# A change to a kernel

A Trainium2 kernel in Tile for eight cores. Each change is traced through the code before it is run; then its result is given, and at the end why.

## The inputs

From the reference program:

~~~python
kernel_name = 'mk_conv_preact_d4_conv_nchw16_r4_77368a'
~~~

The reference program's inputs, by name, type and shape, before any split over the cores:

~~~text
x: bfloat16 [8, 16, 128, 128]
L0_conv_w_experts: bfloat16 [3, 16, 16, 3, 3]
L0_conv_bias: bfloat16 [16]
L0_conv_fc_w: bfloat16 [3, 16]
L0_conv_fc_b: bfloat16 [3]
L1_conv_weight: bfloat16 [16, 1, 3, 3]
L3_conv_w1: bfloat16 [64, 128]
L3_conv_w2: bfloat16 [64, 64]
L3_conv_w3: bfloat16 [64, 64]
L3_conv_w4: bfloat16 [64, 64]
L3_conv_w5: bfloat16 [64, 64]
~~~

## The kernel

This version passes the check below.

~~~python
import numpy as np
import concourse.bass as bass
from concourse import mybir
from concourse.libnrt import PhysicalAddress, get_dma_mask_from_physical, logical_to_physical_core_id
from concourse.mybir import AluOpType as A, ActivationFunctionType as F
BF = mybir.dt.bfloat16
F32 = mybir.dt.float32
WP = 132
def input_shard_spec():
    return {"x": (("core_a", "core_b", "hbm"), None, None, None)}
def _bf16(a):
    return np.ascontiguousarray(a.astype(mybir.dt.np(BF)))
def _consts():
    p = np.arange(128)
    j, c = p // 16, p % 16
    same_c = (c[:, None] == c[None, :]).astype(np.float32)
    gm = ((c[:, None] // 2) == (c[None, :] // 2)).astype(np.float32) / 16.0
    dj = j[:, None] - j[None, :]
    ident = np.eye(128, dtype=np.float32)
    pz = np.arange(96)
    tz, cz, gz = pz // 48, (pz % 48) // 3, pz % 3
    ph = np.zeros((128, 96), np.float32)
    ph[cz, pz] = 1.0
    mk = np.zeros((128, 3, 8), np.float32)
    for dy in range(3):
        for jp in range(8):
            mk[:, dy, jp] = (j == jp + dy - 1)
    dc = (c[:, None] == np.arange(16)[None, :]).astype(np.float32)
    mh = np.zeros((128, 128), np.float32)
    mh[pz, np.where(tz == 1, 7, 0) * 16 + cz] = 1.0
    sel = np.zeros((128, 16), np.float32)
    row = np.arange(64)
    sel[row, (row // 32) * 8 + row % 8] = 1.0
    gs = (p[:, None] // 8 == np.arange(16)[None, :]).astype(np.float32)
    biga = np.concatenate([ident, gm, ph, same_c], 1)
    big = np.concatenate([mh, same_c * (dj >= 0), same_c * (dj <= 0), mk.reshape(128, 24), dc, sel, gs], 1)
    rd = np.zeros((16, 8, 128), np.float32)
    rb = np.zeros((16, 8, 128), np.float32)
    rh = np.zeros((16, 6, 96), np.float32)
    for d in range(8):
        rd[c, d, p] = (j == d)
        rb[c, d, p] = np.abs(j - d) <= 1
    for t in range(2):
        for g in range(3):
            rh[cz, 3 * t + g, pz] = (tz == t) & (gz == g)
    small = np.concatenate([rd.reshape(16, -1), rh.reshape(16, -1), rb.reshape(16, -1)], 1)
    h = np.arange(128)
    cnt1 = np.minimum(h + 8, 127) - np.maximum(h - 8, 0) + 1
    hh = 8 * np.arange(16)[None, :] + j[:, None]
    cnt = cnt1[hh][:, :, None] * cnt1[None, None, :] / 289.0
    return dict(biga=_bf16(biga), big=_bf16(big), small=_bf16(small), cnt=_bf16(cnt.reshape(128, 2048)))
def _flat(t):
    return t.rearrange("p a b -> p (a b)")
def _shift3(ap, off, n):
    f = _flat(ap)
    return bass.AP(f.tensor, f.offset + off, [list(f.ap[0]), [1, 3], [1, n]])
def kernel(tc, ins, outs):
    nc = tc.nc
    cdata = _consts()
    K = {k: nc.inline_tensor(v, name="k_" + k) for k, v in cdata.items()}
    out = outs[0]
    xi = ins["x"][0]
    V, S, T, G, Q = nc.vector, nc.scalar, nc.tensor, nc.gpsimd, nc.sync
    with (
        tc.sbuf_pool(name="cst", bufs=1) as cp,
        tc.sbuf_pool(name="act", bufs=1) as ap,
        tc.sbuf_pool(name="sm", bufs=1) as sp,
        tc.sbuf_pool(name="mlp", bufs=3) as mp,
        tc.manual_schedule(),
    ):
        def cst(name, shape, dt=BF):
            return cp.tile(shape, dt, name="c_" + name)
        def small(name, n=1, dt=F32):
            return sp.tile([128, n], dt, name=name)
        XR = ap.tile([128, 16, 128], BF, name="XR")
        X0 = ap.tile([128, 16, WP], BF, name="X0")
        ZS = ap.tile([32, 16, WP], BF, name="ZS")
        ZX = ap.tile([96, 16, WP], BF, name="ZX")
        E0 = cst("e0", [16, 3, 16, 9])
        CA = cst("ca", [128, cdata["biga"].shape[1]])
        C16 = cst("c16", [16, cdata["small"].shape[1]])
        CB = cst("cb", [128, cdata["big"].shape[1]])
        SW = cst("sw", [16, 13])
        fcb = cst("fcb", [128, 3])
        w1n = cst("w1n", [64, 128])
        WN = [cst(f"wn{l}", [64, 2, 64]) for l in (2, 3, 4)]
        w5n = cst("w5n", [64, 2, 64])
        CNT = cst("cnt", [128, 16, 128])
        Q.dma_start(out=XR[:], in_=xi.rearrange("c (r j) w -> j c r w", j=8))
        w_e = ins["L0_conv_w_experts"]
        S.dma_start(out=E0[:], in_=w_e[:, :, :, :, :].rearrange("n o c a b -> c n o (a b)"))
        S.dma_start(out=C16[:], in_=K["small"][:, :])
        S.dma_start(out=CA[:], in_=K["biga"][:, :])
        S.dma_start(out=CB[:], in_=K["big"][:, :])
        xr = xi.rearrange("c (r j) w -> c r j w", j=8)
        Q.dma_start(out=ZS[0:16, 1:16, 2:130], in_=xr[:, 0:15, 7, :])
        Q.dma_start(out=ZS[16:32, 0:15, 2:130], in_=xr[:, 1:16, 0, :])
        Q.dma_start(out=ZS[0:16, 0:1, 2:130], in_=xi[:, 1:2, :])
        Q.dma_start(out=ZS[16:32, 15:16, 2:130], in_=xi[:, 126:127, :])
        G.dma_start(out=SW[:, 0:3], in_=ins["L0_conv_fc_w"][:, :].rearrange("n c -> c n"))
        G.dma_start(out=SW[:, 3:4], in_=ins["L0_conv_bias"][:, None])
        G.dma_start(out=SW[:, 4:13], in_=ins["L1_conv_weight"][:, :, :, :].rearrange("c one a b -> c (one a b)"))
        G.dma_start(out=fcb[:], in_=ins["L0_conv_fc_b"][None, :].broadcast_to([128, 3]))
        G.dma_start(out=w1n[:], in_=ins["L3_conv_w1"][:, :])
        for wn, l in zip(WN, (2, 3, 4)):
            G.dma_start(out=wn[:], in_=ins[f"L3_conv_w{l}"][:, :].unsqueeze(1).broadcast_to([64, 2, 64]))
        G.dma_start(out=w5n[:], in_=ins["L3_conv_w5"][:, :].unsqueeze(1).broadcast_to([64, 2, 64]))
        G.dma_start(out=CNT[:], in_=K["cnt"][:, :].rearrange("p (r w) -> p r w", r=16))
        def cut(t, pos, n):
            pos[0] += n
            return t[:, pos[0] - n:pos[0]]
        pa_, pb_ = [0], [0]
        ID, gmb, phb, SC = cut(CA, pa_, 128), cut(CA, pa_, 128), cut(CA, pa_, 96), cut(CA, pa_, 128)
        MHL, VP, VN = cut(CB, pb_, 128), cut(CB, pb_, 128), cut(CB, pb_, 128)
        MK = cut(CB, pb_, 24).rearrange("p (a b) -> p a b", a=3)
        DC, SEL, GS = cut(CB, pb_, 16), cut(CB, pb_, 16), cut(CB, pb_, 16)
        VB = (VP, SC, VN)
        RD = C16[:, 0:1024].rearrange("c (d p) -> c d p", d=8)
        RH = C16[:, 1024:1600].rearrange("c (d p) -> c d p", d=6)
        RB = C16[:, 1600:2624].rearrange("c (d p) -> c d p", d=8)
        HZ = cst("hz", [128, 640])
        V.memset(HZ[:], 0.0)
        warm = small("warm", 2)
        V.memset(warm[:], 0.0)
        S.activation(warm[:, 0:1], warm[:, 1:2], F.Exp)
        mhalf = small("mhalf", 2)
        V.memset(mhalf[:, 0:1], -0.5)
        V.memset(mhalf[:, 1:2], 0.5)
        ones = cst("ones", [128, 128], F32)
        V.memset(ones[:], 1.0)
        onec = cst("onec", [128, 1])
        V.memset(onec[:], 1.0)
        EPS = small("EPS", 3)
        V.memset(EPS[:, 0:2], 0.0)
        V.memset(EPS[:, 2:3], 1e-5)
        Y = ap.tile([128, 16, WP], BF, name="Y")
        ZY = ap.tile([96, 16, WP], BF, name="ZY")
        X1 = ap.tile([128, 16, 128], BF, name="X1")
        X2 = ap.tile([128, 18, 144], BF, name="X2")
        X3 = ap.tile([128, 16, 128], BF, name="X3")
        H = ap.tile([128, 18, 128], BF, name="H")
        XN = ap.tile([128, 16, WP], BF, name="XN")
        H3 = ap.tile([128, 18, 128], BF, name="H3")
        WH0 = cst("wh0", [96, 8, 16])
        A1 = cst("a1", [128, 4, 128])
        C1 = cst("c1", [128, 4, 128])
        P1 = cst("p1", [128, 2, 128])
        W5 = cst("w5", [128, 2, 2, 64])
        V.memset(ZS[:, :, 0:2], 0.0)
        V.memset(ZS[:, :, 130:132], 0.0)
        V.memset(WH0[:], 0.0)
        V.memset(Y[:, :, 0:2], 0.0)
        V.memset(Y[:, :, 130:132], 0.0)
        V.memset(ZY[:], 0.0)
        V.memset(X2[:, :, 0:8], 0.0)
        V.memset(X2[:, :, 136:144], 0.0)
        V.memset(X2[:, 0:18:17, 8:136], 0.0)
        for t in (H, H3):
            V.memset(t[:, 0:18:17, :], 0.0)
        V.memset(XN[:, :, 0:2], 0.0)
        V.memset(XN[:, :, 130:132], 0.0)
        V.memset(P1[:], 0.0)
        V.memset(W5[:], 0.0)
        with tc.psum_pool(name="pa", bufs=1) as pa, tc.psum_pool(name="pr", bufs=6) as pr:
            SMP = pa.tile([128, 512], F32, name="SMP")
            SM, PW = SMP[:, 0:128], SMP[:, 128:512]
            DUM = pa.tile([128, 512], F32, name="DUM")
            def acc_tile():
                return pr.tile([128, 512], F32, name="acc")
            def heat(n, w=384):
                for _ in range(n):
                    T.matmul(DUM[:, 0:w], HZ[:, 0:128], HZ[:, 128:128 + w], start=True, stop=True)
            def rows(q):
                return slice(4 * q, 4 * q + 4)
            def stat_pre(bn, mm, bias=None):
                V.bn_aggr(mm[:, 1:3], bn[:].rearrange("p a b -> p (a b)"))
                if bias is not None:
                    V.tensor_scalar(mm[:, 1:2], mm[:, 1:2], bias, None, A.add)
                V.tensor_scalar(mm[:, 0:1], mm[:, 1:2], -1.0, None, A.mult)
                V.scalar_tensor_tensor(mm[:, 2:3], mm[:, 1:2], mm[:, 1:2], mm[:, 2:3], A.mult, A.add)
            def stat_post(ps, tag, eps=True):
                ms, ve = small("ms" + tag, 3), small("ve" + tag)
                if eps:
                    V.tensor_tensor(ms[:], ps, EPS[:], A.add)
                else:
                    V.tensor_copy(ms[:], ps)
                V.scalar_tensor_tensor(ve[:], ms[:, 0:1], ms[:, 1:2], ms[:, 2:3], A.mult, A.add)
                return ms, ve
            def power(ve, tag, k=0):
                rs = small("rs" + tag)
                G.tensor_tensor(rs[:], ve[:], mhalf[:, k:k + 1], A.pow)
                return rs
            ME = cst("me", [128, 3, 3, 8, 16])
            MH = cst("mh", [96, 3, 2, 16])
            EV = E0[:].rearrange("c n o d -> c n d o")
            pj = [acc_tile() for b in range(4)]
            def expand(jp):
                dys = [dy for dy in range(3) if 0 <= jp + dy - 1 < 8]
                o_ap = pj[jp // 3][:, (jp % 3) * 144:(jp % 3) * 144 + 144]
                for i, dy in enumerate(dys):
                    T.matmul(o_ap, RD[:, jp + dy - 1, :], EV[:, :, dy * 3:dy * 3 + 3, :],
                             start=(i == 0), stop=(i == len(dys) - 1))
            def me_copy(b):
                n = min(3, 8 - 3 * b)
                S.copy(ME[:, :, :, 3 * b:3 * b + n, :].rearrange("p n d j o -> p (n d) j o"),
                       pj[b][:, :144 * n].rearrange("p (j m o) -> p m j o", j=n, o=16))
            def x0_copy(q):
                S.copy(X0[:, rows(q), 2:130], XR[:, rows(q), :])
            bn0 = sp.tile([128, 4, 6], F32, name="bn0")
            for q in range(4):
                V.bn_stats(bn0[:, q, :], _flat(XR[:, rows(q), :]))
            x0_copy(0)
            x0_copy(1)
            GMF = cst("gmf", [128, 224], F32)
            S.copy(GMF[:], CA[:, 128:352])
            GM, PH = GMF[:, 0:128], GMF[0:16, 128:224]
            heat(22)
            for jp in range(8):
                expand(jp)
            T.matmul(SM[:, 80:93], SC[0:16, :], SW[:], start=True, stop=True)
            for t in range(2):
                for g in range(3):
                    T.matmul(pj[3][0:96, 48 * t:48 * t + 48], RH[:, 3 * t + g, :], EV[:, :, 6 * t + g, :],
                             start=(g == 0), stop=(g == 2))
            T.matmul(PW[:, 0:64], w1n[:], CA[0:64, 0:64], start=True, stop=True)
            me_copy(0)
            x0_copy(2)
            me_copy(1)
            x0_copy(3)
            G.tensor_copy(X0[:, :, 1:2], XR[:, :, 1:2])
            G.tensor_copy(X0[:, :, 130:131], XR[:, :, 126:127])
            G.tensor_copy(ZS[:, :, 1:2], ZS[:, :, 3:4])
            G.tensor_copy(ZS[:, :, 130:131], ZS[:, :, 128:129])
            Q.dma_start(out=_flat(ZX[:])[:, 1:2111], in_=_shift3(ZS[:], 0, 2110))
            mm0 = small("mm0", 3)
            stat_pre(bn0, mm0)
            T.matmul(SM[:, 0:3], GM, mm0[:], start=True, stop=True)
            fcs = small("fcs", 6)
            S.mul(fcs[:, 0:3], SM[:, 80:83], 0.125)
            S.mul(fcs[:, 3:6], fcb[:], 1.0 / 128.0)
            me_copy(2)
            S.copy(MH[:].rearrange("p n t o -> p t n o"), pj[3][0:96, 0:96].rearrange("p (t n o) -> p t n o", t=2, n=3))
            ms0, ve0 = stat_post(SM[:, 0:3], "0")
            rs0 = power(ve0, "0")
            pool_ = small("pool_")
            V.tensor_tensor(pool_[:], mm0[:, 1:2], ms0[:, 1:2], A.subtract)
            fp = small("fp", 3)
            V.tensor_scalar(fp[:], fcs[:, 0:3], pool_[:], None, A.mult)
            ex = small("ex", 4)
            V.tensor_copy(ex[:, 3:4], ms0[:, 1:2])
            mb = small("mb", 2, BF)
            V.tensor_copy(mb[:, 0:1], ms0[:, 1:2])
            w1T = cst("w1T", [128, 64])
            S.copy(w1T[:], PW[:, 0:64])
            wrep = small("wrep", 13)
            S.copy(wrep[:], SM[:, 80:93])
            b0 = wrep[:, 3:4]
            heat(5)
            fr = small("fr", 3)
            V.scalar_tensor_tensor(fr[:], fp[:], rs0[:], fcs[:, 3:6], A.mult, A.add)
            lg = SM[:, 16:19]
            T.matmul(lg, ones[:], fr[:], start=True, stop=True)
            for t in range(2):
                for g in range(3):
                    T.matmul(PW[0:96, 340:341], RH[:, 3 * t + g, :], SW[:, 4 + 6 * t + g:5 + 6 * t + g],
                             start=(t + g == 0), stop=(t + g == 3))
            T.matmul(PW[0:16, 64:128], GS, w1T[:], start=True, stop=True)
            nm = small("nm")
            V.tensor_reduce(nm[:], lg, mybir.AxisListType.X, A.max, negate=True)
            smx = small("smx")
            S.activation(ex[:, 0:3], lg, F.Exp, bias=nm[:], accum_out=smx[:])
            V.reciprocal(smx[:], smx[:])
            V.tensor_scalar(ex[:, 0:3], ex[:, 0:3], smx[:], rs0[:], A.mult, A.mult)
            w1b = sp.tile([16, 64], BF, name="w1b")
            S.copy(w1b[:], PW[0:16, 64:128])
            w1hf = small("w1hf")
            S.copy(w1hf[0:96, :], PW[0:96, 340:341])
            ac = [acc_tile() for q in range(4)]
            for q in range(4):
                T.matmul(ac[q][:], ID, XR[:, rows(q), :], start=True, stop=False)
            T.matmul(SM[0:96, 24:28], PH, ex[0:16, :], start=True, stop=True)
            W0 = cst("w0", [128, 3, 128])
            exh = sp.tile([96, 4], F32, name="exh")
            def mix(n, dst, src, e):
                if n == 0:
                    V.tensor_scalar(dst, src, e[:, 0:1], None, A.mult)
                else:
                    V.scalar_tensor_tensor(dst, src, e[:, n:n + 1], dst, A.mult, A.add)
            def mix_dx(n, dx):
                mix(n, W0[:, dx, :], ME[:, n, dx].rearrange("p j o -> p (j o)"), ex)
            for n in range(3):
                mix_dx(n, 0)
                mix_dx(n, 1)
            V.tensor_copy(exh[:], SM[0:96, 24:28])
            for n in range(3):
                mix_dx(n, 2)
                mix(n, WH0[:, 0:8:7, :], MH[:, n], exh)
            V.tensor_copy(mb[0:96, 1:2], exh[:, 3:4])
            WHf = _flat(WH0[:])
            bn1 = sp.tile([128, 4, 6], F32, name="bn1")
            bias0 = small("bias0")
            for i in range(3):
                for q in range(4):
                    T.matmul(ac[q][:], W0[:, i, :], X0[:, rows(q), 1 + i:129 + i], start=False, stop=False)
            for q in range(4):
                T.matmul(ac[q][:], WHf, ZX[:, rows(q), 2:130], start=False, stop=True)
                if q == 1:
                    for i in range(3):
                        T.matmul(SM[:, 32:33], W0[:, i, :], mb[:, 0:1], start=(i == 0), stop=False)
                    T.matmul(SM[:, 32:33], WHf, mb[0:96, 1:2], start=False, stop=True)
            V.bn_stats(bn1[:, 0, :], ac[0][:])
            V.scalar_tensor_tensor(bias0[:], SM[:, 32:33], -1.0, b0, A.mult, A.add)
            for q in range(1, 4):
                V.bn_stats(bn1[:, q, :], ac[q][:])
            pA, pC = acc_tile(), acc_tile()
            for d in range(8):
                T.matmul(pA[:, 64 * d:64 * d + 64], RB[:, d, :], w1b[:], start=True, stop=True)
            for d in range(8):
                T.matmul(pC[:, 64 * d:64 * d + 64], RD[:, d, :], w1b[:], start=True, stop=True)
            for i in range(3):
                T.matmul(PW[:, 128 + 64 * i:192 + 64 * i], _flat(WN[i][:]), CA[0:64, 0:64], start=True, stop=True)
            T.matmul(PW[:, 320:336], _flat(w5n[:]), SEL[0:64, :], start=True, stop=True)
            for q in range(4):
                S.activation(_flat(X1[:, rows(q), :]), ac[q][:], F.Identity, bias=bias0[:])
            S.copy(_flat(A1[:]), pA[:])
            E1 = cst("e1", [128, 3, 8], F32)
            e1t = cst("e1t", [128, 3, 8], F32)
            w1s = wrep[:, 4:13].rearrange("p (a b) -> p a b", a=3)
            for dy in range(3):
                tgt = E1 if dy == 0 else e1t
                G.tensor_tensor(tgt[:], MK[:, dy].unsqueeze(1).broadcast_to([128, 3, 8]),
                                w1s[:, dy].unsqueeze(2).broadcast_to([128, 3, 8]), A.mult)
                if dy:
                    G.tensor_tensor(E1[:], E1[:], e1t[:], A.add)
            W1u = cst("w1u", [128, 24, 16])
            G.tensor_tensor(W1u[:], _flat(E1[:]).unsqueeze(2).broadcast_to([128, 24, 16]),
                            DC.unsqueeze(1).broadcast_to([128, 24, 16]), A.mult)
            ac = [acc_tile() for q in range(4)]
            for q in range(4):
                T.matmul(ac[q][:], ID, X1[:, rows(q), :], start=True, stop=False)
            mm1 = small("mm1", 3)
            stat_pre(bn1, mm1, bias0[:])
            T.matmul(SM[:, 40:43], GM, mm1[:], start=True, stop=True)
            ms1, ve1 = stat_post(SM[:, 40:43], "1")
            rs1 = power(ve1, "1")
            heat(5)
            for q in (0, 1, 3):
                S.activation(Y[:, rows(q), 2:130], X1[:, rows(q), :], F.Abs, bias=ms1[:, 0:1])
            ta = mp.tile([128, 4, 128], BF, name="ta")
            V.tensor_scalar(ta[:], X1[:, rows(2), :], ms1[:, 0:1], None, A.add)
            V.scalar_tensor_tensor(Y[:, rows(2), 2:130], ta[:], -1.0, ta[:], A.mult, A.max)
            ZYf = _flat(ZY[:])
            HN = 8 * WP
            Q.dma_start(out=ZYf[0:48, 133:133 + HN - WP - 2], in_=_shift3(Y[112:128], 0, HN - WP - 2))
            Q.dma_start(out=ZYf[48:96, 1:1 + HN - 2], in_=_shift3(Y[0:16], WP, HN - 2))
            S.dma_start(out=ZYf[0:48, HN + 1:2 * HN - 1], in_=_shift3(Y[112:128], HN - WP, HN - 2))
            Q.dma_start(out=ZYf[48:96, HN + 1:2 * HN - WP - 1], in_=_shift3(Y[0:16], HN + WP, HN - WP - 2))
            W1 = cst("w1", [128, 3, 128])
            V.tensor_scalar(_flat(W1[:]), _flat(W1u[:]), rs1[:], None, A.mult)
            T.matmul(SM[0:96, 48:49], PH, rs1[0:16, :], start=True, stop=True)
            rsh = sp.tile([96, 1], F32, name="rsh")
            V.tensor_copy(rsh[:], SM[0:96, 48:49])
            W1H = cst("w1hl", [96, 128])
            V.tensor_scalar(W1H[:], MHL[0:96, :], w1hf[0:96, :], rsh[:], A.mult, A.mult)
            for q in range(4):
                for i in range(3):
                    T.matmul(ac[q][:], W1[:, i, :], Y[:, rows(q), 1 + i:129 + i], start=False, stop=False)
            GK = cst("gk", [128, 128], F32)
            S.mul(_flat(C1[:]), pC[:], -1.0)
            S.copy(P1[:, 0, 0:64], pC[:, 448:512])
            S.copy(P1[:, 1, 64:128], pC[:, 0:64])
            S.mul(GK[:], GM, 1.0 / 2048.0)
            WT = []
            for i in range(3):
                pt = PW[:, 128 + 64 * i:192 + 64 * i]
                wt = cst(f"wt{i}", [128, 2, 64])
                S.copy(wt[:, 0, :], pt)
                S.mul(wt[:, 1, :], pt, -1.0)
                WT.append(wt)
            p5 = PW[:, 320:336]
            for k in range(2):
                for s_i in range(2):
                    for sg in range(2):
                        o = 32 * k + 16 * s_i
                        S.mul(W5[64 * k:64 * k + 64, sg, s_i, o:o + 16], p5[64 * k:64 * k + 64, :], (0.025, -0.025)[sg])
            SQ = small("SQ", 8)
            for q in range(4):
                T.matmul(ac[q][:], W1H[:], ZY[:, rows(q), 2:130], start=False, stop=True)
            s2, s16 = {}, {}
            for q in range(4):
                s2[q] = cst(f"s2{q}", [128, 4, 144])
            junk = mp.tile([128, 512], BF, name="junk")
            def x2(q):
                return X2[:, 1 + 4 * q:5 + 4 * q, :]
            def add2(e, q):
                e.tensor_tensor(s2[q][:, :, 0:142], x2(q)[:, :, 0:142], x2(q)[:, :, 1:143], A.add)
            def widen(q):
                s4 = mp.tile([128, 4, 144], BF, name="s4")
                V.tensor_tensor(s4[:, :, 0:140], s2[q][:, :, 0:140], s2[q][:, :, 2:142], A.add)
                s8 = mp.tile([128, 4, 144], BF, name="s8")
                V.tensor_tensor(s8[:, :, 0:136], s4[:, :, 0:136], s4[:, :, 4:140], A.add)
                V.tensor_tensor(H[:, 1 + 4 * q:5 + 4 * q, :], s8[:, :, 0:128], s8[:, :, 8:136], A.add)
            def evac2(q):
                S.activation(x2(q)[:, :, 8:136], ac[q][:].rearrange("p (a b) -> p a b", a=4), F.Identity,
                             accum_out=SQ[:, 2 * q:2 * q + 1])
            def square(q):
                S.activation(junk[:], ac[q][:], F.Square, accum_out=SQ[:, 2 * q + 1:2 * q + 2])
            evac2(0)
            evac2(1)
            square(0)
            evac2(2)
            square(1)
            evac2(3)
            square(2)
            square(3)
            add2(V, 0)
            widen(0)
            add2(G, 1)
            add2(G, 3)
            widen(1)
            add2(V, 2)
            av = [acc_tile() for q in range(4)]
            def xsum(q):
                for i in range(3):
                    T.matmul(av[q][:], VB[i], X2[:, 4 * q + i:4 * q + i + 4, 16:144], start=(i == 0), stop=False)
            def vsum(q):
                for i in range(3):
                    T.matmul(av[q][:], VB[i], H[:, 4 * q + i:4 * q + i + 4, :], start=False, stop=False)
            def gk(q):
                T.matmul(SM[:, 57:59], GK[:], SQ[:, 2 * q:2 * q + 2], start=(q == 0), stop=(q == 3))
            def wide(q, k, st={}):
                if k == 0:
                    st[q] = mp.tile([128, 4, 144], BF, name="s4"), mp.tile([128, 4, 144], BF, name="s8")
                a4, a8 = st[q]
                if k == 0:
                    V.tensor_tensor(a4[:, :, 0:140], s2[q][:, :, 0:140], s2[q][:, :, 2:142], A.add)
                elif k == 1:
                    V.tensor_tensor(a8[:, :, 0:136], a4[:, :, 0:136], a4[:, :, 4:140], A.add)
                else:
                    V.tensor_tensor(H[:, 1 + 4 * q:5 + 4 * q, :], a8[:, :, 0:128], a8[:, :, 8:136], A.add)
            xsum(0)
            xsum(1)
            gk(0)
            xsum(2)
            gk(1)
            xsum(3)
            vsum(0)
            gk(2)
            gk(3)
            CL = small("CL", 4)
            for i in range(3):
                for hf in range(2):
                    T.matmul(PW[64 * hf:64 * hf + 64, 336 + i:337 + i], WT[i][0:64, 1, :], onec[0:64, :], start=True, stop=True)
            for u in range(2):
                for s_i in range(2):
                    T.matmul(PW[64 * u:64 * u + 64, 339:340], W5[:, 1, s_i, :], onec[:], start=(s_i == 0), stop=(s_i == 1))
            S.copy(CL[:], PW[:, 336:340])
            cl = [CL[:, i:i + 1] for i in range(3)]
            b5 = CL[:, 3:4]
            wide(2, 0)
            wide(2, 1)
            ms2, ve2 = small("ms2", 3), small("ve2")
            DM = cst("dm", [128, 128])
            V.tensor_tensor(ms2[:, 1:3], SM[:, 57:59], EPS[:, 1:3], A.add)
            wide(2, 2)
            V.tensor_scalar(ms2[:, 0:1], ms2[:, 1:2], -1.0, None, A.mult)
            wide(3, 0)
            V.scalar_tensor_tensor(ve2[:], ms2[:, 0:1], ms2[:, 1:2], ms2[:, 2:3], A.mult, A.add)
            sd2 = power(ve2, "2", 1)
            V.tensor_scalar(DM[:], ID, ms2[:, 0:1], 289.0, A.mult, A.mult)
            wide(3, 1)
            wide(3, 2)
            sq, sqf, rq, rq2 = small("sq", 1, BF), small("sqf"), small("rq"), small("rq2")
            V.tensor_scalar(sq[:], sd2[:], 289.0, None, A.mult)
            V.tensor_copy(sqf[:], sq[:])
            DS = cst("ds", [128, 128])
            V.tensor_scalar(DS[:], ID, sqf[:], None, A.mult)
            V.reciprocal(rq[:], sqf[:])
            V.tensor_scalar(rq2[:], rq[:], rq[:], None, A.mult)
            def mpass(q):
                T.matmul(av[q][:], DM[:], CNT[:, rows(q), :], start=False, stop=False)
            def close(q):
                T.matmul(av[q][:], DS[:], X2[:, 1 + 4 * q:5 + 4 * q, 8:136], start=False, stop=True)
            vsum(1)
            for q in range(4):
                mpass(q)
            vsum(2)
            close(0)
            close(1)
            close(2)
            vsum(3)
            close(3)
            bn3 = sp.tile([128, 4, 6], F32, name="bn3")
            for q in range(4):
                V.bn_stats(bn3[:, q, :], av[q][:])
                S.activation(_flat(X3[:, rows(q), :]), av[q][:], F.Copy, scale=rq[:])
            def normalize(q, e=V):
                if e is V:
                    V.tensor_scalar(XN[:, rows(q), 2:130], X3[:, rows(q), :], m3[:], rs3[:], A.add, A.mult)
                else:
                    e.tensor_scalar(XN[:, rows(q), 2:130], X3[:, rows(q), :], rs3[:], nmr[:], A.mult, A.add)
                t3 = mp.tile([128, 4, 128], BF, name="t3")
                e.tensor_tensor(t3[:], XN[:, rows(q), 1:129], XN[:, rows(q), 3:131], A.add)
                e.tensor_tensor(H3[:, 1 + 4 * q:5 + 4 * q, :], t3[:], XN[:, rows(q), 2:130], A.add)
            mm3 = small("mm3", 3)
            stat_pre(bn3, mm3)
            T.matmul(SM[:, 72:75], GM, mm3[:], start=True, stop=True)
            ms3, t3v = stat_post(SM[:, 72:75], "3", False)
            heat(14)
            ve3 = small("ve3b")
            V.tensor_scalar(ve3[:], t3v[:], rq2[:], 1e-5, A.mult, A.add)
            rs3 = power(ve3, "3b")
            m3, nmr = small("m3"), small("nmr")
            V.tensor_scalar(m3[:], ms3[:, 0:1], rq[:], None, A.mult)
            G.tensor_tensor(nmr[:], m3[:], rs3[:], A.mult)
            normalize(0)
        OUT = ap.tile([128, 4, 512], BF, name="OUT")
        GR = [(0, 1), (2, 3), (4, 5), (6,), (7,)]
        box = [nc.dram_tensor(f"box{i}", [8, 16, 2048 * len(g)], BF) for i, g in enumerate(GR)]
        with (
            tc.psum_pool(name="pm", bufs=3) as pm,
            tc.psum_pool(name="po", bufs=2) as po,
            tc.sbuf_pool(name="hh", bufs=1) as hp,
            tc.collective(replica_groups=[list(range(8))], shared_outs=[b[:] for b in box], sems=5) as cc,
        ):
            def send(g):
                us = GR[g]
                q, nj, j0 = us[0] // 2, 4 * len(us), 4 * (us[0] % 2)
                for arm in tc.SwitchCoreId([mybir.EngineType.Pool, mybir.EngineType.SP], n=256):
                    rank = arm.logical % 8
                    root = logical_to_physical_core_id(arm.logical - rank, arm.node_id_4, trn_type="TRN2")
                    pa = PhysicalAddress.from_phys(root)
                    mask = get_dma_mask_from_physical(arm.pa.phys, root)
                    es = [e for e in range(16) if mask >> e & 1]
                    per = len(es) // nj
                    dst = box[g][rank].rearrange("c (r j w) -> j c r w", j=nj, w=128)
                    tr = []
                    for j in range(nj):
                        m = sum(1 << e for e in es[per * j:per * j + per])
                        p0 = 16 * (j0 + j)
                        tr.append(bass.RemoteDMATransfer(
                            dma_engine_mask=m,
                            srcs=[OUT[p0:p0 + 16, q, :].rearrange("p (r w) -> p r w", w=128)],
                            dsts=[bass.Dst(dst[j], rid=pa.rid, pnc=pa.pnc, write_sem=cc.sems[g].sem)]))
                    if rank:
                        cc.remote_dma_fused(tr)
                        continue
                    if g == 0:
                        cc.wait_entry_barrier(synchronizes=[])
                    for k in range(4):
                        Q.dma_start(out=out[0, :, 32 * q + 8 * k + j0:32 * q + 8 * k + j0 + nj, :].rearrange("c j w -> j c w"),
                                    in_=OUT[16 * j0:16 * j0 + 16 * nj, q, 128 * k:128 * k + 128])
                    tot = 0
                    for r in range(1, 8):
                        ph = logical_to_physical_core_id(arm.logical + r, arm.node_id_4, trn_type="TRN2")
                        tot += bin(get_dma_mask_from_physical(ph, root)).count("1") // nj * nj
                    cc.wait_inc(cc.sems[g], tot, acquire=[box[g][:]])
                    ov, bx = out[1:8, :, 32 * q:32 * q + 32, :], box[g][1:8, :, :]
                    if len(us) == 2:
                        Q.dma_start(out=ov.rearrange("a c h w -> (a c) (h w)"), in_=bx.rearrange("a c f -> (a c) f"))
                    else:
                        ov = ov.rearrange("a c (r jj j) w -> (a c) r jj (j w)", jj=2, j=4)[:, :, us[0] % 2, :]
                        Q.dma_start(out=ov, in_=bx.rearrange("a c (r f) -> (a c) r f", r=4))
            HT = [[hp.tile([128, 2, 512], BF, name=f"h{u}{c}") for c in "xme"] for u in range(8)]
            ps_, po_ = {}, {}
            def flat3(u):
                return [_flat(t[:]) for t in HT[u]]
            def step_p(u8, l):
                q, u = u8 // 2, u8 % 2
                ps = ps_[u8] = pm.tile([128, 2, 512], F32, name="ps")
                if l == 0:
                    for k in range(2):
                        jp = 2 * u + k
                        mm = [(C1[:, jp, :], XN[:, 4 * q:4 * q + 4, 2:130]), (A1[:, jp, :], H3[:, 1 + 4 * q:5 + 4 * q, :])]
                        if jp == 0:
                            mm.append((P1[:, 0, :], H3[:, 4 * q:4 * q + 4, :]))
                        if jp == 3:
                            mm.append((P1[:, 1, :], H3[:, 4 * q + 2:4 * q + 6, :]))
                        for i, (w, r) in enumerate(mm):
                            T.matmul(ps[:, k, :], w, r, start=(i == 0), stop=(i == len(mm) - 1))
                else:
                    w = WT[l - 1]
                    for i, (sg, t) in enumerate(zip((0, 1, 0), HT[u8])):
                        for b in range(2):
                            for a in range(2):
                                sl = slice(64 * a, 64 * a + 64)
                                T.matmul(ps[64 * (b ^ a):64 * (b ^ a) + 64, a, :], w[sl, sg, :], t[sl, b ^ a, :],
                                         start=(i == 0), stop=(i == 2))
            def step_v(u8, l, eng):
                xf, src = flat3(u8)[0], _flat(ps_[u8][:])
                if eng == "A" and l == 0:
                    S.copy(xf, src)
                elif eng == "A":
                    S.activation(xf, src, F.Identity, bias=cl[l - 1])
                elif l == 0:
                    V.tensor_copy(xf, src)
                else:
                    V.tensor_scalar(xf, src, cl[l - 1], None, A.add)
            def step_f(g):
                po_[g] = po.tile([128, 512], F32, name="pso")
                n = 0
                for sg, ti in ((0, 0), (1, 1), (0, 2)):
                    for s_i in range(2):
                        for u in GR[g]:
                            T.matmul(po_[g][64 * (u % 2):64 * (u % 2) + 64, :], W5[:, sg, s_i, :], HT[u][ti][:, s_i, :],
                                     start=(n == 0), stop=(n == 5))
                        n += 1
            def step_o(g):
                q, u = GR[g][0] // 2, GR[g][0] % 2
                p = slice(64 * u, 64 * u + 64 * len(GR[g]))
                V.scalar_tensor_tensor(OUT[p, q, :], po_[g][p, :], b5[p, :], _flat(X3[p, rows(q), :]), A.add, A.add)
                send(g)
            POOLQ = (2, 3,)
            order = (
                "P00 N10 P10 V00A M00 P20 V10D E00 P01 V20A M10 P40 V01D E10 M20 P11 M01 E20 V40D P30 E01 V11D P60 "
                "V30A M40 M11 E40 M30 P02 V60D E11 P70 V02D E30 P41 V70A M60 M02 P31 V41D E60 P21 E02 M70 P50 M41 "
                "V21D E70 V31A V50D E41 P12 M21 M50 M31 E21 P03 V12D E31 V03D P32 E50 P61 M12 V32A M03 P51 V61D E12 "
                "P22 M32 P13 E03 M61 V51D E32 V22D P42 E61 M51 V13A P33 M22 V42D E51 P52 M13 E22 M42 V33D P23 E13 "
                "V52D P62 E42 F00 V23A M33 M52 V62D E33 P71 E52 M23 O00 P53 E23 V71D P43 V53A F10 M62 M71 V43D E62 "
                "P63 E71 M53 O10 P72 E53 M43 V72D E43 F20 V63A M72 E72 O20 P73 M63 E63 F30 V73D M73 O30 E73 F40 O40 "
            )
            for q in POOLQ:
                normalize(q, G)
            for step in order.split():
                k, a = step[0], int(step[1])
                if k == "P":
                    step_p(a, int(step[2]))
                elif k == "V":
                    step_v(a, int(step[2]), step[3])
                elif k == "M":
                    xf, mf, ef = flat3(a)
                    V.tensor_scalar(mf, xf, 0.0, None, A.min)
                elif k == "E":
                    xf, mf, ef = flat3(a)
                    S.activation(ef, mf, F.Exp)
                elif k == "N":
                    normalize(a)
                elif k == "F":
                    step_f(a)
                elif k == "O":
                    step_o(a)
~~~

## The check

Each version is built for the chip and then run in the instruction-level simulator with its race detector on. The run must end, and the outputs must be finite and agree with the reference within bounds. A version can fail by a data race, a semaphore race, a deadlock, NaN or inf, wrong values, a read of memory that it has not written, or a refusal by the build. The simulator fills memory that was never written with NaN and refuses most reads of bytes that still belong to an earlier tile. Tile gives a tile its slot at its first write; tiles of one tag take their slots in the order in which the code first writes them, while other ready work may be reordered; a deadlock over slots is found when the kernel is built. The race detector takes semaphore waits and drains, with what follows from them, as order. Queue order serves between TensorE's matmuls and transposes, except in the row-tile case below; on another engine it does not order a compute instruction's write after an earlier compute instruction's read, whatever the distance. It also counts as data races, when nothing orders them, two engines on one PSUM bank and 32-partition quadrant, reads included; two matmuls from different row tiles of one tiling mode into one bank and quadrant; and two Pool instructions in which different Q7 cores both read or both write the same 16 partitions, the cores being counted from each operand's start partition. A wait on an engine's compute instruction covers its earlier compute instructions. Most reads of SBUF or PSUM bytes last written under another tensor's name are refused, padding included.

## Change 1, to the kernel above

~~~diff
--- before.py
+++ after.py
@@ -516,51 +516,49 @@
             normalize(0)
         OUT = ap.tile([128, 4, 512], BF, name="OUT")
         GR = [(0, 1), (2, 3), (4, 5), (6,), (7,)]
-        box = [nc.dram_tensor(f"box{i}", [8, 16, 2048 * len(g)], BF) for i, g in enumerate(GR)]
+        box = [ap.tile([128, 4, 4 * len(g), 128], BF, name=f"box{i}") for i, g in enumerate(GR)]
+        own = nc.partition_id(engines=[mybir.EngineType.Pool, mybir.EngineType.SP])
         with (
             tc.psum_pool(name="pm", bufs=3) as pm,
             tc.psum_pool(name="po", bufs=2) as po,
             tc.sbuf_pool(name="hh", bufs=1) as hp,
             tc.collective(replica_groups=[list(range(8))], shared_outs=[b[:] for b in box], sems=5) as cc,
         ):
+            cc.wait_entry_barrier(synchronizes=[])
             def send(g):
                 us = GR[g]
                 q, nj, j0 = us[0] // 2, 4 * len(us), 4 * (us[0] % 2)
-                for arm in tc.SwitchCoreId([mybir.EngineType.Pool, mybir.EngineType.SP], n=256):
+                tot = 0
+                for arm in tc.SwitchCoreId([mybir.EngineType.Pool], n=256):
                     rank = arm.logical % 8
                     root = logical_to_physical_core_id(arm.logical - rank, arm.node_id_4, trn_type="TRN2")
                     pa = PhysicalAddress.from_phys(root)
-                    mask = get_dma_mask_from_physical(arm.pa.phys, root)
-                    es = [e for e in range(16) if mask >> e & 1]
+                    es = [e for e in range(16) if get_dma_mask_from_physical(arm.pa.phys, root) >> e & 1]
                     per = len(es) // nj
-                    dst = box[g][rank].rearrange("c (r j w) -> j c r w", j=nj, w=128)
+                    if arm.logical < 8 and rank:
+                        tot += per * nj
                     tr = []
                     for j in range(nj):
-                        m = sum(1 << e for e in es[per * j:per * j + per])
                         p0 = 16 * (j0 + j)
+                        d = dict(rid=pa.rid, pnc=pa.pnc, write_sem=cc.sems[g].sem)
                         tr.append(bass.RemoteDMATransfer(
-                            dma_engine_mask=m,
-                            srcs=[OUT[p0:p0 + 16, q, :].rearrange("p (r w) -> p r w", w=128)],
-                            dsts=[bass.Dst(dst[j], rid=pa.rid, pnc=pa.pnc, write_sem=cc.sems[g].sem)]))
+                            dma_engine_mask=sum(1 << e for e in es[per * j:per * j + per]),
+                            pieces=[([OUT[p0:p0 + 16, q, 128 * r:128 * r + 128]],
+                                     [bass.Dst(box[g][16 * rank:16 * rank + 16, r, j, :], **d)]) for r in range(4)]))
                     if rank:
                         cc.remote_dma_fused(tr)
-                        continue
-                    if g == 0:
-                        cc.wait_entry_barrier(synchronizes=[])
+                with tc.If(own == 0):
                     for k in range(4):
-                        Q.dma_start(out=out[0, :, 32 * q + 8 * k + j0:32 * q + 8 * k + j0 + nj, :].rearrange("c j w -> j c w"),
+                        h0 = 32 * q + 8 * k + j0
+                        Q.dma_start(out=out[0, :, h0:h0 + nj, :].rearrange("c j w -> j c w"),
                                     in_=OUT[16 * j0:16 * j0 + 16 * nj, q, 128 * k:128 * k + 128])
-                    tot = 0
-                    for r in range(1, 8):
-                        ph = logical_to_physical_core_id(arm.logical + r, arm.node_id_4, trn_type="TRN2")
-                        tot += bin(get_dma_mask_from_physical(ph, root)).count("1") // nj * nj
                     cc.wait_inc(cc.sems[g], tot, acquire=[box[g][:]])
-                    ov, bx = out[1:8, :, 32 * q:32 * q + 32, :], box[g][1:8, :, :]
+                    ov = out[1:8, :, 32 * q:32 * q + 32, :]
                     if len(us) == 2:
-                        Q.dma_start(out=ov.rearrange("a c h w -> (a c) (h w)"), in_=bx.rearrange("a c f -> (a c) f"))
+                        Q.dma_start(out=ov.rearrange("a c h w -> (a c) (h w)"), in_=box[g][16:128].rearrange("p r j w -> p (r j w)"))
                     else:
                         ov = ov.rearrange("a c (r jj j) w -> (a c) r jj (j w)", jj=2, j=4)[:, :, us[0] % 2, :]
-                        Q.dma_start(out=ov, in_=bx.rearrange("a c (r f) -> (a c) r f", r=4))
+                        Q.dma_start(out=ov, in_=box[g][16:128].rearrange("p r j w -> p r (j w)"))
             HT = [[hp.tile([128, 2, 512], BF, name=f"h{u}{c}") for c in "xme"] for u in range(8)]
             ps_, po_ = {}, {}
             def flat3(u):
~~~

### Trace

1. The diff in order.
- `box` becomes five SBUF tiles `[128, 4, 4*len(g), 128]` in pool `ap` (bufs=1, names box0 to box4), replacing DRAM tensors `[8, 16, 2048*len(g)]`.
- `own = nc.partition_id(...)` is a new value on Pool and SP.
- `cc.wait_entry_barrier(synchronizes=[])` moves from the rank-0 arm of group 0 to the top of the collective, on all cores.
- The switch covers Pool only. `tot` is summed while the arms are traced, over `arm.logical < 8 and rank`.
- Each `RemoteDMATransfer` has four `pieces` instead of one source and one destination.
- Core 0's work moves from the arm into `with tc.If(own == 0)`.
- The final DMAs read `box[g][16:128]`.

2. Space. Per partition the boxes take 8192 bytes for each of three pairs and 4096 for each of two singles: 32768 bytes. The other `act` tiles come to about 56 KB, `hh` is 24 tiles of 2048 = 49152, `mlp` is 3 × (1024 + 1024 + 1152 + 1152 + 1024) = 16128, and the constants are about 31 KB. With small tiles the sum is near 190 KB, far from the roughly 208 KiB the Trainium skill gives as usable. Space closes.

3. Do the boxes inherit another tile's bytes? `ap` is open from the start to the end of the kernel, each box has its own name, and bufs is 1. No earlier tile of those tags exists and no `ap` slot is released to them. The remote destination is written as `box[g][...]`, so the bytes carry the name under which they are read.

4. Operand shapes for a pair, g=0: q=0, nj=8, j0=0. Rank 1, j=0, r=0: source `OUT[0:16, 0, 0:128]` is [16,128]; destination `box[0][16:32, 0, 0, :]` is [16,128]. Middle: rank 4, j=5, r=2 sends `OUT[80:96, 0, 256:384]` to `box[0][64:80, 2, 5, :]`. Last: rank 7, j=7, r=3 sends `OUT[112:128, 0, 384:512]` to `box[0][112:128, 3, 7, :]`. Partitions are in dim 0 on both sides, and no later dim steps partitions, as the Trainium skill demands of SBUF access patterns.

5. Single groups, g=3 and g=4: q=3, nj=4, j0=0 or 4. For g=4, j=0 takes p0=64 and j=3 takes p0=112, inside the 64..128 written by `step_o(4)`. The destination index j runs 0..3 in a box of 4. All in bounds.

6. Is every byte read by core 0 written? Ranks 1..7 fill partitions 16..127, and every (r, j) pair is covered: 4×8 or 4×4. Partitions 0..15 stay unwritten, but both output DMAs start at 16. `acquire=[box[g][:]]` names the whole tile for ordering; no compute or DMA reads those sixteen partitions.

7. Values. A partition of OUT is 16·j+c and a column is 128·r+w; the image row is 32q+8r+j. The pair box in order (r, j, w) gives row 8r+j, equal to `(h w)` of 32 rows: [112,4096] on both sides. For singles, `box[g][16:128]` as `p r (j w)` is [112,4,512], and the output view with jj = `us[0] % 2` is [112,4,512] also. Box partition 16·rank+c minus 16 is index (a c) of `out[1:8]`. Values agree.

8. Semaphore totals. The old root arm summed engine counts rounded down to a multiple of nj over seven peers. The new sum adds `per * nj` with `per = len(es) // nj`, the same rounding, for logical 1..7. With a full mask of 16, nj=8 gives per=2, 16 per rank and 112 in total; nj=4 gives per=4 and 112 again. The loop is Python, so `tot` is complete before `cc.wait_inc`. Could an arm with logical below 8 be traced for more than one node, doubling `tot`? The arm enumeration is not printed, so that stays open.

9. Could four pieces multiply the increments? Each piece's `Dst` carries `write_sem=cc.sems[g].sem`, where earlier a transfer had one `Dst`. If each piece counted, 448 would arrive against a wait of 112, and the box read would race. The transfer is still one object with one engine mask; the pieces list replaces its sources and destinations, and the total is kept per engine. How the builder counts is not printed, so no fault follows from the printed lines.

10. Barrier. Formerly the call `cc.wait_entry_barrier` stood only in the rank-0 arm of group 0. Now the barrier call precedes every send on every core. `synchronizes=[]` names no local access to hold, and none touches a box earlier. The barrier comes before the Pool's `normalize(q, G)`; it depends on peers entering, not on any peer's later data, so no cycle arises.

11. Core 0's branch. The local output DMAs and the wait sit in one `If` on a value held by Pool and SP. `wait_inc` with `acquire` orders the following `Q.dma_start` after the arrivals, as before. Other cores skip the branch. Core 0 skips sending because `if rank:` fails. Peers' sends need only their own OUT, written by `step_o` just before, so core 0's wait is met.

12. Does OUT change under a transfer? Each (partition range, q) of OUT is written once: pairs use q 0..2, and the singles split q=3 by partitions 0..63 and 64..127. No later write collides with a send or a local DMA.

13. Overall. The printed lines show consistent shapes, complete coverage, an equal count and a barrier ahead of the remote SBUF writes. The riskiest access is core 0's read of `box[g][16:128]`, closed by `cc.wait_inc(cc.sems[g], tot, acquire=[box[g][:]])`. The residual risk is the count per piece, which would show as a race, and then a doubled `tot`, which would hang. The forecast is a pass.

Verdict before the run: it passes the check (chance of passing: 66 in 100).

### Result

The version deadlocked.

~~~text
concourse.bass_interp.DeadlockException: Deadlock detected!
 Core 0 deadlocked waiting for Sem96 (barrier_Pool_Activation_PE_DVE_SP_gather), sem=3 is_ge 4 in instruction I-5328
 Core 0 deadlocked waiting for Sem101 (collective_0_88), sem=80 is_ge 160 in instruction I-5820
~~~

## Trying a fix

On core 0, `Sem101` stands at 80 and I-5820 waits for 160. Whichever group it serves, seven peers with at most 16 engines each add at most 112, so 160 cannot be a single pass over them. It is twice the 80 that arrived. Step 8 left this open: the change's `tot += per * nj` likely runs in two arms per logical core below 8, one per node variant. `Sem96` at 3 of 4 is likely the other engines waiting for the held one. The old root arm reset `tot` and counted its seven peers once. A repair must count each rank once. Keying the count by rank does so for all five groups and keeps the Pool-only switch and core 0's branch.

~~~diff
--- before.py
+++ after.py
@@ -529,5 +529,5 @@
                 us = GR[g]
                 q, nj, j0 = us[0] // 2, 4 * len(us), 4 * (us[0] % 2)
-                tot = 0
+                tot = {}
                 for arm in tc.SwitchCoreId([mybir.EngineType.Pool], n=256):
                     rank = arm.logical % 8
@@ -537,5 +537,5 @@
                     per = len(es) // nj
                     if arm.logical < 8 and rank:
-                        tot += per * nj
+                        tot[rank] = per * nj
                     tr = []
                     for j in range(nj):
@@ -553,5 +553,5 @@
                         Q.dma_start(out=out[0, :, h0:h0 + nj, :].rearrange("c j w -> j c w"),
                                     in_=OUT[16 * j0:16 * j0 + 16 * nj, q, 128 * k:128 * k + 128])
-                    cc.wait_inc(cc.sems[g], tot, acquire=[box[g][:]])
+                    cc.wait_inc(cc.sems[g], sum(tot.values()), acquire=[box[g][:]])
                     ov = out[1:8, :, 32 * q:32 * q + 32, :]
                     if len(us) == 2:
~~~

A repeated arm now overwrites its rank's entry, so the sum has seven terms and should equal the 80 that arrived. The patch adds no tile and no access. If node variants gave different masks, the last would win, but the exact factor of two speaks for equal totals. The remaining risk is a race or a further wait that the hang hid, for instance in the per-piece transfers; it weighs less than the recount. Chance of passing: 85 in 100.

The patched version passed the check.

The pass confirms that counting each rank once meets the arrivals; the patched version was not run on a chip. It cures the fault, adds no order and gives up no part of the change; `send` serves all five groups. "one per node variant" is a guess at the left-out arm enumeration, which no run shows. That the overwriting arm matches the running one is borne out only for the cores run.

## Why change 1 failed

The deciding rule is that a wait must not exceed the increments that come; the Trainium skill lists unsatisfiable semaphore waits as a cause of hangs. `cc.wait_inc` itself holds nothing: the announced count holds the later read of `box[g]`, so the waiter is likely core 0's `Q.dma_start` from `box[g][16:128]`. Before the change, `tot = 0` and the sum over `r in range(1, 8)` stood inside one arm, so duplicate arms could not add up. Every announced count is also waited for at the end of the kernel, so a chip given this announced count would hang as well.

The trace in hindsight. Step 8 asked the right question, "Could an arm with logical below 8 be traced for more than one node, doubling `tot`?", and left it open. Step 13 then listed "an equal count" among the things that the printed lines show, which they did not, and forecast a pass. The printed code gave reason to suspect doubling: `n=256` stands beside `arm.node_id_4`, and a node has 16 chips of 8 cores, 128 in all. That a logical number is unique across the arms was an assumption.

Step 8 reached 112 only on the condition of "a full mask of 16". Fewer increments arrived, so the masks are not all full; `get_dma_mask_from_physical` was never evaluated.

Step 11's "core 0's wait is met" considered only whether peers send, not how many increments were demanded.

Step 9's fear of a fourfold count is answered: the patched version keeps the four pieces, does not multiply its total by them, and passed.

To carry over. When a semaphore total moves from inside one switch arm to a sum gathered across all traced arms, count how many arms meet the condition, since every arm is traced while only one runs on a core. Key the sum by sender, or form it in a way that does not depend on how many arms are traced, as the old root arm did.
